# Cross-attention, causal self-attention and top-two mixture-of-experts feed-forward layer

A Trainium2 kernel in raw Bass, and a series of changes to it. Each change is traced through the code, then its result is given.

The kernel takes 4096 tokens as eight groups of four 128-row tiles, held in two lanes of buffers. Each engine but sync runs its own stream through `schedule`, whose beats of eight slots overlap the linear cross-attention of the next group, the self-attention of the current one, the gating of the previous one and the scatter of the one before that. Pool scatters each token row, with its index and gate weight, into `sorted_dram` by expert, over rows that were blanked first. In the second phase sync loads 128-row blocks into a ring of eight `rows` buffers, the tensor, scalar and vector engines run the expert layers, and Pool sends the rows back to `result_dram` by index. Counting semaphores with `wait_ge` provide the order between engines and DMAs.

## The inputs

The reference program's inputs, by name, type and shape:

~~~text
x: float32 [64, 64, 128]
ctx_1024: float32 [64, 64, 128]
mask_BxS2_ff1: float32 [64, 64]
L0_xattn_wq: float32 [128, 128]
L0_xattn_wk: float32 [128, 128]
L0_xattn_wv: float32 [128, 128]
L0_xattn_ln_gamma: float32 [128]
L0_xattn_ln_beta: float32 [128]
L0_xattn_dense_w: float32 [128, 128]
L0_xattn_dense_b: float32 [128]
L0_ffn_ln1_g: float32 [128]
L0_ffn_ln1_b: float32 [128]
L0_ffn_ln2_g: float32 [128]
L0_ffn_ln2_b: float32 [128]
L0_ffn_Wq: float32 [128, 128]
L0_ffn_bq: float32 [128]
L0_ffn_Wk: float32 [128, 128]
L0_ffn_bk: float32 [128]
L0_ffn_Wv: float32 [128, 128]
L0_ffn_bv: float32 [128]
L0_ffn_Wp: float32 [128, 128]
L0_ffn_bp: float32 [128]
L0_ffn_gate_W: float32 [128, 8]
L0_ffn_gate_b: float32 [8]
L0_ffn_exp_W1: float32 [8, 128, 512]
L0_ffn_exp_b1: float32 [8, 512]
L0_ffn_exp_W2: float32 [8, 512, 128]
L0_ffn_exp_b2: float32 [8, 128]
~~~

## The kernel

This version passes the check below. Parts that the changes do not touch are left out, as marked.

~~~python
from contextlib import ExitStack
import concourse.bass as bass
from concourse import mybir
ALU = mybir.AluOpType
ACT = mybir.ActivationFunctionType
AX = mybir.AxisListType
F32 = mybir.dt.float32
F32R = mybir.dt.float32r
BF16 = mybir.dt.bfloat16
U32 = mybir.dt.uint32
I32 = mybir.dt.int32
P = 128
LANES = (0, 1)
EPS_X = 1e-5
EPS_K = 1e-6
EPS_A = 1e-6
MASKED = -1e30
def xattn_attention_moe(nc: bass.Bass, a, out):
    B, S, D = a["x"].shape
    HEADS = 16
    HD = D // HEADS
    TILES = B * S // P
    T = 4
    N = T * P
    GROUPS = TILES // T
    E, _, H = a["L0_ffn_exp_W1"].shape
    CH = H // P
    BPT = P // S
    HG = HEADS // 2
    UNITS = 2 * T
    SCALE = float(HD) ** -0.5
    TOKENS = B * S
    ROW = D + 2
    BLOCKS = (2 * TOKENS + E * (P - 1)) // P
    SPARE = E * TOKENS
    RING = 8
    PAIRS = 2 * TOKENS
    assert D == P and BPT == 2 and HG * S == 512
    x_v = a["x"].rearrange("(g t b) s d -> g (b s) t d", t=T, b=BPT)
# ... lines 40 to 44 left out
    with ExitStack() as ctx:
        def sb(name, shape, dt=F32):
            return ctx.enter_context(nc.sbuf_tensor(name, shape, dt))
        def lanes(name, shape, dt=F32):
            return [sb(f"{name}{u}", shape, dt) for u in LANES]
        def sems(names):
            return [ctx.enter_context(nc.semaphore(n)) for n in names.split()]
        bank = [ctx.enter_context(nc.psum_tensor(f"bank{k}", [P, 512], F32)) for k in range(8)]
# ... lines 53 to 94 left out
        xpb = place[2][:, 0, :, :]
        xnT, cT, qp = (place[2][:, i, :, :].rearrange("p t d -> p (t d)") for i in (1, 2, 3))
        zed, y = [place[3][:, u, :, :] for u in LANES], [place[3][:, 2 + u, :, :] for u in LANES]
        sq = place[4][:, 0:3, :, :].rearrange("p w t d -> p w (t d)")
        vp = place[4][:, 3, :, :]
        att = place[5][:, 0:2, :, :].rearrange("p w t d -> p w (t d)")
        xa = place[5][:, 2, :, :]
        em = lanes("em", [P, T])
        em2 = sb("em2", [P, T])
        emb = sb("emb", [P, T, BPT])
        stats = sb("stats", [P, T, 6])
        mv = sb("mv", [P, T, 2])
        x_ve = sb("x_ve", [P, T])
# ... lines 108 to 167 left out
        (w_loaded, cT_ps, em2_ok, emb_ok, xpb_ok, xn_ok, kf_ok, out_ok,
         stored, xT_ok, lg_ok, cT_ok, xT_ps, k_ps, qbd_ok, q_ps, vbd_ok, v_ps, qn_ok, qT_ps, kp_ok, vn_ok,
         ks_ps, vp_ok, qr_ok, kv_ps, kvz_ok, qp_ok, au_ps, att_ok, aT_ps, aT_ok, o_ps, h_ok, hT_ps, hT_ok,
         kf_ps, qf_ps, vf_ps, km0_ok, km_ok, s_ps, mx_ok, sm_ps, p_ok, pT_ps, pT_ok, y_ok, pv_ps, yT_ps, yT_ok,
         f_ps, a_ok, aT2_ps, h2T_ok, lg_ps, consts, w_ready, res_ok, mid_ps, y2_ps, sq_ok, o2_ok, dl_ok, e_ok, mid_ok, setup, x_var, x_rstd, x1_ok,
         ss_ok, qkv_rstd, value_step, oss_ok, o_rstd, z_var, z_rstd, z_ok, zb_ok, a_var, a_rstd, xa_ok, xs_b,
         sum_ok, kn_ok, key_step, den_step, osum_ok, og_ok, zs_b, kb0_ok, rden_ok, as_b, top_ok, topi_ok, gate_step, zeroed, centred,
         picked_ok, copied_ok, rank_ps, rank_ok, slot_step, slot_ok, seen_ok, filled, blank_ok,
         count_ps, table, table_ok, moe_loaded, rT_ps, rT_ok, y2_ok, back_ok, half_ok) = sems(
            "w_loaded cT_ps em2_ok emb_ok xpb_ok xn_ok kf_ok out_ok stored "
            "xT_ok lg_ok cT_ok xT_ps k_ps qbd_ok q_ps vbd_ok v_ps qn_ok qT_ps kp_ok vn_ok ks_ps vp_ok qr_ok "
            "kv_ps kvz_ok qp_ok au_ps att_ok aT_ps aT_ok o_ps h_ok hT_ps hT_ok kf_ps qf_ps vf_ps km0_ok km_ok "
            "s_ps mx_ok sm_ps p_ok pT_ps pT_ok y_ok pv_ps yT_ps yT_ok f_ps a_ok aT2_ps h2T_ok lg_ps consts "
            "w_ready res_ok mid_ps y2_ps sq_ok o2_ok "
            "dl_ok e_ok mid_ok setup x_var x_rstd x1_ok ss_ok qkv_rstd value_step oss_ok o_rstd z_var z_rstd "
            "z_ok zb_ok a_var a_rstd xa_ok xs_b sum_ok kn_ok key_step den_step osum_ok og_ok zs_b kb0_ok "
            "rden_ok as_b top_ok topi_ok gate_step zeroed centred "
            "picked_ok copied_ok rank_ps rank_ok slot_step slot_ok seen_ok filled blank_ok "
            "count_ps table table_ok moe_loaded rT_ps rT_ok y2_ok back_ok half_ok")
        c_loaded = sems("c_loaded0 c_loaded1")
        x_loaded = sems("x_loaded0 x_loaded1")
        m_loaded = sems("m_loaded0 m_loaded1")
        scattered = sems("scattered0 scattered1")
        w1_loaded = sems("w1_loaded0 w1_loaded1 w1_loaded2 w1_loaded3")
        row_loaded = sems(" ".join(f"row_loaded{i}" for i in range(RING)))
        returned = sems(" ".join(f"returned{i}" for i in range(RING)))
        y_loaded = sems(" ".join(f"y_loaded{i}" for i in range(GROUPS)))
        def col(v):
            return v.rearrange("(p o) -> p o", o=1)
        def row(v):
            return v.rearrange("(o n) -> o n", o=1)
        def t4(ap):
            return ap.rearrange("p (t d) -> p t d", t=T)
        def over_d(ap):
            return ap.unsqueeze(2).broadcast_to([P, ap.shape[1], D])
        def over_t(ap):
            return ap.unsqueeze(1).broadcast_to([ap.shape[0], T, ap.shape[1]])
        def half(b):
            return slice(b * S, b * S + S)
# ... lines 207 to 223 left out
        def schedule(eng, opening, front, slot, finish):
            def beat(k, u):
                fixed = isinstance(k, int)
                nxt = None if fixed and k + 1 >= GROUPS else (k + 1, 1 - u)
                later = None if fixed and k + 2 >= GROUPS else (k + 2, u)
                prev = None if fixed and k < 1 else (k - 1, 1 - u)
                routed = None if fixed and k < 2 else (k - 2, u)
                for n in range(UNITS):
                    slot(n, (k, u), nxt, later, prev, routed)
            opening(0, 0)
            front(0, 0)
            opening(1, 1)
            beat(0, 0)
            beat(1, 1)
            with eng.Fori(0, GROUPS // 2 - 2) as r:
                beat(2 * r + 2, 0)
                beat(2 * r + 3, 1)
            for k in range(GROUPS - 2, GROUPS):
                beat(k, k % 2)
            finish(GROUPS - 1, 1)
        sorted_dram = nc.dram_tensor("sorted_rows", (SPARE + GROUPS * P, ROW), F32, kind="Internal").ap()
        sorted_v = sorted_dram.rearrange("(m p) c -> p m c", p=P)
        result_dram = nc.dram_tensor("result_rows", (PAIRS, D), F32, kind="Internal").ap()
        result_v = result_dram.rearrange("(j g p t) d -> g j p t d", j=2, g=GROUPS, t=T)
        send_w = [send[u][:, :, :, D + 1] for u in LANES]
        send_i = [send[u][:, :, :, D].bitcast(U32) for u in LANES]
        with nc.Block() as block:
            @block.sync
            def _(sp):
                for dst, src in weights:
                    sp.dma_start(dst, src).then_inc(w_loaded, 16)
                def load(u, group):
                    sp.dma_start(c_sb[u][:, :, :], ctx_v[group]).then_inc(c_loaded[u], 16)
                    sp.dma_start(x_sb[u][:, :, :], x_v[group]).then_inc(x_loaded[u], 16)
                    sp.dma_start(em[u][:, :], em_v[group], allow_slow_non_contiguous=True).then_inc(m_loaded[u], 16)
                for u in LANES:
                    load(u, u)
                for e in range(E):
                    sp.dma_start(w2[:, e, :, :], w2_v[e]).then_inc(moe_loaded, 16)
                    sp.dma_start(b1[:, e, :], b1_v[:, e, :], allow_slow_non_contiguous=True).then_inc(moe_loaded, 16)
                sp.dma_start(b2[:, :, :].rearrange("p e d -> p (e d)"),
                             a["L0_ffn_exp_b2"].rearrange("e d -> (e d)").rearrange("(o n) -> o n", o=1)
                             .broadcast_to([P, E * D])).then_inc(moe_loaded, 16)
                with sp.Fori(0, GROUPS // 2 - 1) as r:
                    for u in LANES:
                        k = 2 * r + u
                        sp.wait_ge(cT_ps, k + 1)
                        sp.wait_ge(em2_ok, k + 1)
                        sp.wait_ge(emb_ok, k + 1)
                        sp.wait_ge(xpb_ok, k + 1)
                        sp.wait_ge(xn_ok, k + 1)
                        load(u, k + 2)
                for u in LANES:
                    sp.wait_ge(scattered[u], GROUPS // 2 * 2 * T * 16)
                sp.wait_ge(table_ok, 1)
                def load_block(i, s):
                    turn, turn4 = (i - s) // RING, (i - s % 4) // 4
                    expert = sp.value_load(expert_of[0:1, bass.ds(i, 1)], min_val=0, max_val=E - 1)
                    place_of = sp.value_load(row_of[0:1, bass.ds(i, 1)], min_val=0, max_val=SPARE + (GROUPS - 1) * P)
                    if not (isinstance(i, int) and i < RING):
                        sp.wait_ge(returned[s], turn * 16)
                    sp.dma_start(rows[s][:, :], sorted_dram[bass.ds(place_of, P), :]).then_inc(row_loaded[s], 16)
                    if not (isinstance(i, int) and i < 4):
                        sp.wait_ge(mid_ps, 2 * i - 6)
                    sp.dma_start(w1[s % 4][:, :], a["L0_ffn_exp_W1"][bass.ds(expert, 1)].rearrange("o p h -> (o p) h"))\
                      .then_inc(w1_loaded[s % 4], 16)
# ... lines 290 to 296 left out
                for s in range(RING):
                    sp.wait_ge(returned[s], ((BLOCKS - 1 - s) // RING + 1) * 16)
                for g in range(GROUPS):
                    for j in range(2):
                        sp.dma_start(first[2 * g + j], result_v[g][j]).then_inc(y_loaded[g], 16)
                for g in range(GROUPS):
                    sp.wait_ge(out_ok, g + 1)
                    sp.dma_start(out_v[g], acc[:, g, :, :]).then_inc(stored, 16)
                sp.wait_ge(stored, 16 * GROUPS)
            @block.tensor
            def _(pe):
                F0, F1, F2 = front_bank
                def per_tile(psum, lhsT, rhs):
                    for t in range(T):
                        last = pe.matmul(t4(psum[:, :])[:, t, :], lhsT[:, t * P:t * P + P], rhs, start=True, stop=True)
                    return last
                def transposes(psum, src):
                    for t in range(T):
                        last = pe.transpose(t4(psum[:, :])[:, t, :], src[:, t, :], ident[:, :])
# ... lines 316 to 348 left out
                    for t in range(T):
                        last = pe.matmul(F0[:, t * BPT:t * BPT + BPT], kp[:, t, :], emb[:, t, :], start=True, stop=True)
                    last.then_inc(ks_ps, 1)
                def key_values(k):
                    pe.wait_ge(vp_ok, k + 1)
                    pe.wait_ge(qr_ok, k + 1)
                    for b in range(BPT):
                        for t in range(T):
                            last = pe.matmul(t4(front_bank[1 + b][:, :])[:, t, :], kp[half(b), t, :],
                                             vp[half(b), t, :], start=True, stop=True)
                    last.then_inc(kv_ps, 1)
                def linear_attention(k, part):
                    if part == 0:
                        pe.wait_ge(kvz_ok, k + 1)
                        pe.wait_ge(qp_ok, k + 1)
                    for c in range(HD + 1):
                        dst, at = (front_bank[part], c * S) if c < HD else (F2, part * S)
                        for b4 in range(4):
                            t, b = 2 * part + b4 // 2, b4 % 2
                            last = pe.matmul(dst[b4 * 32:b4 * 32 + 32, at:at + S], kvz[:, t, b, c, :],
                                             qp[:, t * P + b * S:t * P + b * S + S], start=True, stop=True)
                    last.then_inc(au_ps, 1)
# ... lines 371 to 376 left out
                    last.then_inc(aT_ps, 1)
                def dense(k):
                    pe.wait_ge(aT_ok, k + 1)
                    pe.matmul(t4(F1[:, :]), ones_r[:, :], over_t(db_hi[:, :]), start=True, stop=True)
                    pe.matmul(t4(F1[:, :]), ones_r[:, :], over_t(db_lo[:, :]), start=False, stop=True,
                              skip_group_check=True)
                    for t in range(T):
                        last = pe.matmul(t4(F1[:, :])[:, t, :], xnT[:, t * P:t * P + P], wx[:, 3, :],
                                         start=False, stop=True, skip_group_check=True)
                    last.then_inc(o_ps, 1)
                def h_T(k):
                    pe.wait_ge(h_ok, k + 1)
                    transposes(F0, hn).then_inc(hT_ps, 1)
# ... lines 390 to 395 left out
                def scores(k, u, n):
# ... lines 397 to 399 left out
                    else:
                        if n == 1:
                            pe.wait_ge(qbd_ok, 2 * k + 2)
                        pe.wait_ge(km_ok, k * (UNITS - 1) + n)
                    bank_n = score_bank[n % 2]
                    pe.matmul(bank_n[:, :], ident_bf[:, :], causal[:, :].unsqueeze(1).broadcast_to([P, HG, S]),
                              start=True, stop=False)
                    pe.matmul(bank_n[:, :], qbd[u][:, n % 2, n // 2, :], km[n % 2][:, :, :],
                              start=False, stop=True).then_inc(s_ps, 1)
                def subtract_max(k, n):
                    pe.wait_ge(mx_ok, k * UNITS + (n + 1))
                    pe.matmul(score_bank[n % 2][:, :], neg_ident[:, :],
                              mx[:, n % 2, :].unsqueeze(2).broadcast_to([P, HG, S]),
                              start=False, stop=True, skip_group_check=True).then_inc(sm_ps, 1)
                def probs_T(k, n):
                    pe.wait_ge(p_ok, k * UNITS + (n + 1))
                    for j in range(4):
                        last = pe.transpose(probT_bank[:, j * P:j * P + P], pr[:, n % 2, j * P:j * P + P], ident[:, :])
                    last.then_inc(pT_ps, 1)
                def probs_values(k, u, n):
# ... lines 420 to 425 left out
                    W = 2 * BPT * (HD + 1)
# ... lines 427 to 532 left out
                def finish(k, u):
                    y_T(k, u)
                    project_out(k)
                    ranks(k - 1)
                    a_T(k, u)
                    gate_logits(k)
                    ranks(k)
                    pe.wait_ge(seen_ok, k + 2)
                    pe.matmul(pv_bank[0:1, 320:320 + E], ones_bf[:, 0:1], seen_bf[:, :], start=True, stop=True)\
                      .then_inc(count_ps, 1)
# ... lines 543 to 546 left out
                def rows_T(i, s):
                    pe.wait_ge(row_loaded[s], ((i - s) // RING + 1) * 16)
                    if not (isinstance(i, int) and i < 2):
                        pe.wait_ge(rT_ok, i - 1)
                    pe.transpose(turned[s % 2][:, 0:P], rows[s][:, 0:D], ident[:, :]).then_inc(rT_ps, 1)
                def middle(i, s):
                    pe.wait_ge(rT_ok, i + 1)
                    pe.wait_ge(w1_loaded[s % 4], ((i - s % 4) // 4 + 1) * 16)
                    if not (isinstance(i, int) and i < 2):
                        pe.wait_ge(mid_ok, CH * (i - 1))
                    for c in range(CH):
                        last = pe.matmul(hidden[2 * (s % 2) + c // 2][:, c % 2 * P:c % 2 * P + P],
                                         w1[s % 4][:, c * P:c * P + P], hT[s % 2][:, :], start=True, stop=True)
                        if c % 2:
                            last.then_inc(mid_ps, 1)
                def output(i, s):
                    expert = pe.value_load(expert_of[0:1, bass.ds(i, 1)], min_val=0, max_val=E - 1)
                    if not (isinstance(i, int) and i < 2):
                        pe.wait_ge(y2_ok, i - 1)
                    for c in range(CH):
                        pe.wait_ge(mid_ok, CH * i + c + 1)
                        last = pe.matmul(result[s % 2][:, 0:D], mid[s % 2][:, c, :],
                                         w2[:, bass.ds(expert, 1), c, :].rearrange("p o d -> p (o d)"),
                                         start=c == 0, stop=c == CH - 1)
                    last.then_inc(y2_ps, 1)
                def block_of(i, s):
                    fixed = isinstance(i, int)
                    if not (fixed and i + 1 >= BLOCKS):
                        middle(i + 1, (s + 1) % RING)
                    if not (fixed and i + 2 >= BLOCKS):
                        rows_T(i + 2, (s + 2) % RING)
                    output(i, s)
                pe.wait_ge(table_ok, 1)
                pe.wait_ge(moe_loaded, (2 * E + 1) * 16)
                rows_T(0, 0)
                rows_T(1, 1)
                middle(0, 0)
                for i in range(2):
                    block_of(i, i)
                with pe.Fori(0, (BLOCKS - 2) // RING) as r:
# ... lines 587 to 591 left out
            def _(act):
                A = nc.scalar.activation
                F0, F1, F2 = front_bank
                def copy_cT(k):
                    act.wait_ge(cT_ps, k + 1)
                    if not (isinstance(k, int) and k == 0):
                        act.wait_ge(v_ps, k)
                    nc.scalar.copy(cT[:, :], end_bank[:, :]).then_inc(cT_ok, 1)
                def copy_xT(k):
                    act.wait_ge(xT_ps, k + 1)
                    if not (isinstance(k, int) and k == 0):
                        act.wait_ge(o_ps, k)
                    nc.scalar.copy(xnT[:, :], end_bank[:, :]).then_inc(xT_ok, 1)
                def squares(k):
                    for w, src, ready in ((1, F1, k_ps), (0, F2, q_ps), (2, F0, v_ps)):
                        act.wait_ge(ready, k + 1)
                        last = A(sq[:, w, :], src[:, :], ACT.Square)
                    last.then_inc(sq_ok, 1)
                def q_relu(k):
                    act.wait_ge(qT_ps, k + 1)
                    A(qp[:, :], F2[:, :], ACT.Relu, bias=cols[:, BX], scale=cols[:, GX]).then_inc(qr_ok, 1)
                def copy_aT(k):
                    act.wait_ge(aT_ps, k + 1)
                    for part in range(2):
                        last = nc.scalar.copy(
                            xnT[:, part * 256:part * 256 + 256].rearrange("p (b h n) -> p n b h", b=4, n=4),
                            (F2, F0)[part][:, :].rearrange("p (n b x h) -> p n b x h", n=4, b=4, x=2)[:, :, :, 0, :])
                    last.then_inc(aT_ok, 1)
                def square_o(k):
                    act.wait_ge(o_ps, k + 1)
                    A(sq[:, 0, :], F1[:, :], ACT.Square).then_inc(o2_ok, 1)
                def copy_hT(k):
                    act.wait_ge(hT_ps, k + 1)
                    A(h1T[:, :, :], t4(F0[:, :]), ACT.Identity, bias=cols[:, B1], scale=cols[:, G1]).then_inc(hT_ok, 1)
                def keys(k, u):
                    act.wait_ge(kf_ps, k + 1)
                    for g in range(2):
                        for b in range(BPT):
# ... lines 630 to 633 left out
                def exp_scores(k, n):
                    act.wait_ge(sm_ps, k * UNITS + (n + 1))
                    A(pr[:, n % 2, :], score_bank[n % 2][:, :], ACT.Exp).then_inc(p_ok, 1)
                def copy_pT(k, n):
                    act.wait_ge(pT_ps, k * UNITS + (n + 1))
                    if not (isinstance(k, int) and k * UNITS + n == 0):
                        act.wait_ge(pv_ps, k * UNITS + n)
                    nc.scalar.copy(pT[:, :, :], probT_bank[:, :].rearrange("p (j q) -> p j q", j=4)).then_inc(pT_ok, 1)
                def copy_yT(k):
                    act.wait_ge(yT_ps, k + 1)
                    nc.scalar.copy(yT[:, :], end_bank[:, :]).then_inc(yT_ok, 1)
                def copy_h2T(k):
                    act.wait_ge(aT2_ps, k + 1)
                    A(hgT[:, :, :], t4(end_bank[:, :]), ACT.Identity, bias=cols[:, B2], scale=cols[:, G2])\
                        .then_inc(h2T_ok, 1)
                def second_copy(k, u):
                    act.wait_ge(a_ok, k + 1)
                    nc.scalar.copy(send[u][:, :, 1, 0:D], send[u][:, :, 0, 0:D]).then_inc(copied_ok, 1)
                def exp_gap(k):
                    act.wait_ge(dl_ok, k + 1)
                    A(dlt[:, :], dlt[:, :], ACT.Exp).then_inc(e_ok, 1)
# ... lines 655 to 657 left out
                def front(k, u):
# ... lines 659 to 663 left out
                    keys(k, u)
                def slot(n, unit, nxt, later, prev, routed):
                    k, u = unit
                    exp_scores(k, n)
                    if nxt and n == 3:
                        q_relu(nxt[0])
                    if nxt and n == 5:
                        copy_aT(nxt[0])
                    if later and n == 7:
                        copy_cT(later[0])
                    if prev and n == 0:
                        copy_yT(prev[0])
                    copy_pT(k, n)
                    if nxt:
                        if n == 0:
                            squares(nxt[0])
                        if n == 5:
                            square_o(nxt[0])
                    if prev:
                        if n == 5:
                            copy_h2T(prev[0])
                        if n == 6:
                            second_copy(*prev)
                        if n == 7:
                            exp_gap(prev[0])
                    if later and n == 7:
                        copy_xT(later[0])
                    if nxt and n == 7:
                        copy_hT(nxt[0])
                        keys(*nxt)
                def finish(k, u):
                    copy_yT(k)
                    copy_h2T(k)
                    second_copy(k, u)
                    exp_gap(k)
                act.wait_ge(blank_ok, 1)
                for n in range(RING):
                    step = (SPARE // P + GROUPS) // RING
                    act.dma_start(sorted_v[:, n * step:n * step + step, :],
                                  blank[:, :].unsqueeze(1).broadcast_to([P, step, ROW])).then_inc(filled, 16)
                act.wait_ge(consts, 1)
                act.wait_ge(w_ready, 1)
                schedule(act, opening, front, slot, finish)
                hidden = (bank[2], bank[4], bank[5], bank[6])
                def gelu(i, s):
                    expert = act.value_load(expert_of[0:1, bass.ds(i, 1)], min_val=0, max_val=E - 1)
                    if not (isinstance(i, int) and i < 2):
                        act.wait_ge(y2_ps, i - 1)
                    for c in range(CH):
                        if c % 2 == 0:
                            act.wait_ge(mid_ps, 2 * i + c // 2 + 1)
                        A(mid[s][:, c, :], hidden[2 * s + c // 2][:, c % 2 * P:c % 2 * P + P], ACT.Gelu,
                          bias=b1[:, bass.ds(expert, 1), c]).then_inc(mid_ok, 1)
                act.wait_ge(table_ok, 1)
                act.wait_ge(moe_loaded, (2 * E + 1) * 16)
                gelu(0, 0)
                gelu(1, 1)
                with act.Fori(1, BLOCKS // 2) as r:
                    for s in range(2):
                        gelu(2 * r + s, s)
                for i in range(BLOCKS // 2 * 2, BLOCKS):
                    gelu(i, i % 2)
            @block.gpsimd
            def _(pool):
                G = nc.gpsimd
                steps = [0]
                def step(ins):
                    steps[0] += 1
                    ins.then_inc(setup, 1)
                    pool.wait_ge(setup, steps[0])
                def keep(ap, fill, compare, base, pattern, channel):
                    step(G.affine_select(out=ap, in_=ap, compare_op=compare, fill=fill, base=base,
                                         pattern=pattern, channel_multiplier=channel))
# ... lines 737 to 745 left out
                G.iota(blank[:, D:D + 1].bitcast(I32), pattern=[[0, 1]], base=PAIRS, channel_multiplier=1)\
                 .then_inc(blank_ok, 1)
                for j in range(2):
                    step(G.iota(row0[:, :, j], pattern=[[1, T]], base=j * TOKENS, channel_multiplier=T,
# ... lines 750 to 786 left out
                def qkv_scale(k):
                    pool.wait_ge(ss_ok, k + 1)
                    inv_sqrt(rs[:, :], ve[:, :], 3 * T).then_inc(qkv_rstd, 1)
                def values(k):
                    pool.wait_ge(vn_ok, k + 1)
                    pool.wait_ge(em2_ok, k + 1)
                    G.tensor_tensor(vp[:, :, :], vp[:, :, :], over_t(gamma_b[:, :]), ALU.mult).then_inc(value_step, 1)
                    pool.wait_ge(value_step, 2 * k + 1)
                    G.tensor_tensor(vp[:, :, :], vp[:, :, :], over_t(beta_b[:, :]), ALU.add).then_inc(value_step, 1)
                    pool.wait_ge(value_step, 2 * k + 2)
                    G.tensor_tensor(vp[:, :, :], vp[:, :, :], over_d(em2[:, :]), ALU.mult).then_inc(vp_ok, 1)
                def o_scale(k):
                    pool.wait_ge(oss_ok, k + 1)
                    inv_sqrt(rs[:, 0:T], ve[:, 0:T], T).then_inc(o_rstd, 1)
                def zh_scale(k):
                    pool.wait_ge(z_var, k + 1)
                    inv_sqrt(rs[:, 0:2 * T], ve[:, 0:2 * T], 2 * T).then_inc(z_rstd, 1)
                def z_bias(k, u):
                    pool.wait_ge(z_ok, k + 1)
                    G.tensor_tensor(zed[u][:, :, :], zed[u][:, :, :], over_t(bp_b[:, :]), ALU.add).then_inc(zb_ok, 1)
                def head_keys(k, u, n):
                    if n == 1:
                        pool.wait_ge(kf_ok, k + 1)
                    if not (isinstance(k, int) and k * UNITS + n < 2):
                        pool.wait_ge(s_ps, k * UNITS + (n - 1))
                    t = n // 2
                    G.tensor_tensor(km[n % 2][:, :, :],
                                    kb[u][:, n % 2, t * S:t * S + S].unsqueeze(1).broadcast_to([P, HG, S]),
                                    head8[:, :].unsqueeze(2).broadcast_to([P, HG, S]), ALU.mult).then_inc(km_ok, 1)
                def a_scale(k):
                    pool.wait_ge(a_var, k + 1)
                    inv_sqrt(e_rs[:, :], e_ve[:, :], T).then_inc(a_rstd, 1)
                def keep_residual(k, u):
                    pool.wait_ge(xa_ok, k + 1)
                    G.tensor_tensor(acc[:, k, :, :], x1[u][:, :, :], xa[:, :, :], ALU.add).then_inc(res_ok, 1)
                def scatter(k, u, j):
                    if j == 0:
                        pool.wait_ge(filled, RING * 16)
                        pool.wait_ge(slot_ok, k + 1)
                        pool.wait_ge(copied_ok, k + 1)
                    for t in range(T // 2 * (j % 2), T // 2 * (j % 2) + T // 2):
                        G.indirect_dma_start(
                            out=sorted_dram, out_offset=bass.IndirectOffsetOnAxis(ap=slot_u[u][:, j // 2, t:t + 1], axis=0),
                            in_=send[u][:, t, j // 2, :], in_offset=None).then_inc(scattered[u], 16)
                def opening(k, u):
                    x_scale(k)
# ... lines 833 to 835 left out
                    values(k)
                    o_scale(k)
                    zh_scale(k)
                    head_keys(k, u, 1)
                def slot(n, unit, nxt, later, prev, routed):
                    k, u = unit
                    for unit_n in {0: (2,), 1: (3,), 3: (6,), 4: (7,)}.get(n, ()):
                        head_keys(k, u, unit_n)
                    if prev and n == 3:
                        a_scale(prev[0])
                        keep_residual(*prev)
                    if n == 0:
                        z_bias(k, u)
                    if later and n == 5:
                        x_scale(later[0])
                    if nxt:
                        if n == 0:
                            x_and_mask(*nxt)
                        if n == 1:
                            qkv_scale(nxt[0])
                        if n == 2:
                            values(nxt[0])
                    if n == 1:
                        head_keys(k, u, 4)
                    if n == 2:
                        head_keys(k, u, 5)
                    if nxt:
                        if n == 5:
                            o_scale(nxt[0])
                        if n == 6:
                            zh_scale(nxt[0])
                        if n == 7:
                            head_keys(*nxt, 1)
                    if routed and n >= 4:
                        scatter(*routed, n - 4)
                def finish(k, u):
                    a_scale(k)
                    keep_residual(k, u)
                    for j in range(4):
                        scatter(k - 1, 1 - u, j)
                    for j in range(4):
                        scatter(k, u, j)
                schedule(pool, opening, front, slot, finish)
                def send_back(i, s):
                    pool.wait_ge(back_ok, i + 1)
                    G.indirect_dma_start(
                        out=result_dram, out_offset=bass.IndirectOffsetOnAxis(ap=rows[s][:, D:D + 1].bitcast(U32), axis=0),
                        in_=back[s % 4][:, :], in_offset=None, bounds_check=PAIRS - 1, oob_is_err=False).then_inc(returned[s], 16)
                for i in range(BLOCKS):
                    send_back(i, i % RING)
            @block.vector
            def _(dve):
                V = nc.vector
                F0, F1, F2 = front_bank
                def moments(src, st, out):
                    for t in range(T):
                        V.bn_stats(st[:, t, :], src[:, t, :])
# ... lines 893 to 895 left out
                    return last
                def normalize(dst, src, m, r):
                    for t in range(T):
                        last = V.tensor_scalar(dst[:, t, :], src[:, t, :], m[:, t, 0:1], r[:, t:t + 1],
                                               ALU.subtract, ALU.mult)
                    return last
                def x_moments(k, u):
                    dve.wait_ge(x_loaded[u], (k // 2 + 1) * 16)
                    moments(x_sb[u], stats, mv).then_inc(xs_b, 1)
                    dve.wait_ge(xs_b, k + 1)
                    V.tensor_scalar(x_ve[:, :], mv[:, :, 1], EPS_X, None, ALU.add).then_inc(x_var, 1)
                def x_normal(k, u):
                    dve.wait_ge(x_rstd, k + 1)
# ... lines 909 to 911 left out
                def mask_columns(k, u):
                    dve.wait_ge(m_loaded[u], (k // 2 + 1) * 16)
                    V.tensor_tensor(emb[:, :, :], em[u][:, :].unsqueeze(2).broadcast_to([P, T, BPT]),
                                    batch2[:, :].unsqueeze(1).broadcast_to([P, T, BPT]), ALU.mult).then_inc(emb_ok, 1)
                def qkv_sums(k):
                    dve.wait_ge(sq_ok, k + 1)
                    V.tensor_reduce(ss[:, :], sq[:, :, :].rearrange("p w (t d) -> p (w t) d", t=T), AX.X,
                                    ALU.add).then_inc(sum_ok, 1)
# ... lines 920 to 936 left out
                def key_values(k):
                    dve.wait_ge(ks_ps, k + 1)
                    V.tensor_tensor(
                        kvz[:, :, :, HD, 0:HEADS].rearrange("p t b h -> p (t b) h"),
                        F0[:, 0:T * BPT].unsqueeze(2).broadcast_to([P, T * BPT, HEADS]),
                        head16[:, :].unsqueeze(1).broadcast_to([P, T * BPT, HEADS]), ALU.mult)
                    dve.wait_ge(kv_ps, k + 1)
                    for b in range(BPT):
                        last = V.tensor_tensor(
                            kvz[:, :, b, 0:HD, 0:HEADS].rearrange("p t d h -> p t h d"),
                            front_bank[1 + b][:, :].rearrange("p (t h d) -> p t h d", t=T, h=HEADS),
                            head16[:, :].unsqueeze(1).unsqueeze(3).broadcast_to([P, T, HEADS, HD]), ALU.mult)
                    last.then_inc(kvz_ok, 1)
# ... lines 950 to 1014 left out
                def score_max(k, n):
                    dve.wait_ge(s_ps, k * UNITS + (n + 1))
                    if not (isinstance(k, int) and k * UNITS + n < 2):
                        dve.wait_ge(sm_ps, k * UNITS + (n - 1))
                    V.tensor_reduce(mx[:, n % 2, :], score_bank[n % 2][:, :].rearrange("p (h k) -> p h k", h=HG),
                                    AX.X, ALU.max).then_inc(mx_ok, 1)
                def attended(k, u, n):
                    t = n // 2
                    pv = pv_bank[:, 0:HG * 4 * (HD + 1)].rearrange("p (h b o c) -> p h b o c", h=HG, b=BPT, o=2)
                    dve.wait_ge(pv_ps, k * UNITS + (n + 1))
                    V.reciprocal(rden[:, :].rearrange("p (h o) -> p h o", o=2), pv[:, :, 0, :, HD]).then_inc(rden_ok, 1)
                    dve.wait_ge(rden_ok, k * T + (t + 1))
                    for b in range(BPT):
                        last = V.tensor_tensor(
                            y[u][half(b), t, :].rearrange("p (h o d) -> p h o d", h=HG, o=2), pv[half(b), :, b, :, 0:HD],
                            rden[half(b), :].rearrange("p (h o) -> p h o", o=2).unsqueeze(3)
                            .broadcast_to([S, HG, 2, HD]), ALU.mult)
                    last.then_inc(y_ok, 1)
# ... lines 1033 to 1078 left out
                def slots(k, u):
                    dve.wait_ge(rank_ps, k + 1)
                    V.tensor_tensor(rank[:, :, :], pv_bank[:, 288:288 + T * E].rearrange("p (t e) -> p t e", t=T),
                                    over_t(region[:, :]), ALU.add).then_inc(rank_ok, 1)
                    V.tensor_reduce(added[:, :], picked[:, :, :].rearrange("p t e -> p e t"), AX.X, ALU.add).then_inc(slot_step, 1)
                    V.tensor_scalar(row0[:, :, :], row0[:, :, :], float(N), None, ALU.add)
                    dve.wait_ge(rank_ok, k + 1)
                    V.tensor_tensor(hot[:, :, :, :].rearrange("p j t e -> p j (t e)"),
                                    hot[:, :, :, :].rearrange("p j t e -> p j (t e)"),
                                    rank[:, :, :].rearrange("p t e -> p (t e)").unsqueeze(1).broadcast_to([P, 2, T * E]),
                                    ALU.mult).then_inc(slot_step, 1)
                    dve.wait_ge(slot_step, 4 * k + 2)
                    V.tensor_tensor(seen[:, :], seen[:, :], added[:, :], ALU.add).then_inc(slot_step, 1)
                    V.tensor_reduce(slot_f[:, :, :].rearrange("p j t -> p (j t)"),
                                    hot[:, :, :, :].rearrange("p j t e -> p (j t) e"), AX.X, ALU.add).then_inc(slot_step, 1)
                    dve.wait_ge(slot_step, 4 * k + 4)
                    V.tensor_copy(slot_u[u][:, :, :], slot_f[:, :, :]).then_inc(slot_ok, 1)
                    V.tensor_copy(seen_bf[:, :], seen[:, :]).then_inc(seen_ok, 1)
                def opening(k, u):
                    x_moments(k, u)
# ... lines 1099 to 1112 left out
                def slot(n, unit, nxt, later, prev, routed):
                    k, u = unit
                    if n == 0:
                        score_max(k, 0)
                        self_values(k, u)
                    if n + 1 < UNITS:
                        score_max(k, n + 1)
                    if routed and n == 2:
                        dve.wait_ge(pv_ps, k * UNITS + n)
                        slots(*routed)
                    if n % 2 == 0 and n:
                        attended(k, u, n - 1)
                    if n == 0:
                        z_normal(k, u)
                    if prev:
# ... lines 1128 to 1168 left out
                def finish(k, u):
                    project_out(k, u)
                    slots(k - 1, 1 - u)
                    a_normal(k, u)
                    copy_logits(k)
                    top_two(k)
                    gates(k, u)
                    slots(k, u)
                def then(n):
                    dve.wait_ge(table, n)
# ... lines 1179 to 1217 left out
                V.tensor_reduce(db_sum[:, :], db_raw[:, :], AX.X, ALU.add)
                V.tensor_scalar(neg_ident[:, :], ident[:, :], -1.0, None, ALU.mult).then_inc(centred, 1)
                dve.wait_ge(centred, 1)
                V.tensor_scalar(w_sum[:, :], w_sum[:, :], -1.0 / D, None, ALU.mult)
                V.tensor_scalar(db_sum[:, :], db_sum[:, :], -1.0 / D, None, ALU.mult).then_inc(centred, 1)
                dve.wait_ge(centred, 2)
                V.tensor_tensor(wx[:, :, :], w_raw[:, :, :], w_sum[:, :].unsqueeze(2).broadcast_to([P, 4, D]), ALU.add)
                V.tensor_scalar(db_row[:, :], db_raw[:, :], db_sum[:, :], None, ALU.add).then_inc(centred, 1)
                dve.wait_ge(centred, 3)
                V.tensor_copy(db_hi[:, :], db_row[:, :]).then_inc(centred, 1)
# ... lines 1228 to 1232 left out
                def turn(i, s):
                    dve.wait_ge(rT_ps, i + 1)
                    if not (isinstance(i, int) and i < 2):
                        dve.wait_ge(mid_ps, 2 * i - 2)
                    V.tensor_scalar(hT[s % 2][:, :], turned[s % 2][:, 0:P], cols[:, G2], cols[:, B2], ALU.mult, ALU.add)\
                        .then_inc(rT_ok, 1)
                def weigh(i, s):
# ... lines 1240 to 1242 left out
                                    b2[:, bass.ds(expert, 1), :].rearrange("p o d -> p (o d)"), ALU.add).then_inc(y2_ok, 1)
                    dve.wait_ge(y2_ok, i + 1)
                    if not (isinstance(i, int) and i < 4):
                        dve.wait_ge(returned[(s + 4) % RING], ((i - 4) - (s + 4) % RING) // RING * 16 + 16)
                    V.tensor_scalar(back[s % 4][:, :], plain[s % 2][:, :], rows[s][:, D + 1:D + 2], None, ALU.mult)\
                        .then_inc(back_ok, 1)
                dve.wait_ge(moe_loaded, (2 * E + 1) * 16)
                turn(0, 0)
                turn(1, 1)
                for i in range(2):
                    turn(i + 2, i + 2)
                    weigh(i, i)
                for i in range(2, RING):
# ... lines 1256 to 1271 left out
_INS = ['x', 'ctx_1024', 'mask_BxS2_ff1', 'L0_xattn_wq', 'L0_xattn_wk', 'L0_xattn_wv', 'L0_xattn_ln_gamma',
# ... lines 1273 to 1276 left out
def kernel(**inputs):
# ... lines 1278 to 1283 left out
    for name in _INS:
        arr = _np.ascontiguousarray(inputs[name])
        arrays[f"in_{name}_dram"] = arr
        args[name] = nc.dram_tensor(f"in_{name}_dram", arr.shape, _mybir.dt.from_np(arr.dtype), kind="ExternalInput").ap()
    out = nc.dram_tensor("out_0_dram", (64, 64, 128), _mybir.dt.float32, kind="ExternalOutput").ap()
# ... lines 1289 to 1292 left out
~~~

## The check

Each version is built for the chip and then run in the instruction-level simulator with its race detector on. The run must end, and the outputs must be finite and agree with the reference within bounds. A version can fail by a data race (a PSUM bank conflict among them), a semaphore race, a deadlock, NaN or inf, wrong values, a read of memory that it has not written, or a refusal by the build. The simulator fills memory that was never written with NaN and refuses most reads of bytes that still belong to an earlier tile.

## Change 1, to the kernel above

~~~diff
--- before.py
+++ after.py
@@ -187,6 +187,7 @@
         c_loaded = sems("c_loaded0 c_loaded1")
         x_loaded = sems("x_loaded0 x_loaded1")
         m_loaded = sems("m_loaded0 m_loaded1")
+        filled = sems("filled0 filled1")
         scattered = sems("scattered0 scattered1")
         w1_loaded = sems("w1_loaded0 w1_loaded1 w1_loaded2 w1_loaded3")
         row_loaded = sems(" ".join(f"row_loaded{i}" for i in range(RING)))
@@ -242,7 +243,8 @@
                 beat(k, k % 2)
             finish(GROUPS - 1, 1)
         sorted_dram = nc.dram_tensor("sorted_rows", (SPARE + GROUPS * P, ROW), F32, kind="Internal").ap()
-        sorted_v = sorted_dram.rearrange("(m p) c -> p m c", p=P)
+        sorted_v = sorted_dram[0:SPARE, :].rearrange("(e g q p) c -> g p e q c", e=E, g=GROUPS, q=T)
+        spare_v = sorted_dram[SPARE:SPARE + GROUPS * P, :].rearrange("(m p) c -> p m c", p=P)
         result_dram = nc.dram_tensor("result_rows", (PAIRS, D), F32, kind="Internal").ap()
         result_v = result_dram.rearrange("(j g p t) d -> g j p t d", j=2, g=GROUPS, t=T)
         send_w = [send[u][:, :, :, D + 1] for u in LANES]
@@ -256,8 +258,16 @@
                     sp.dma_start(c_sb[u][:, :, :], ctx_v[group]).then_inc(c_loaded[u], 16)
                     sp.dma_start(x_sb[u][:, :, :], x_v[group]).then_inc(x_loaded[u], 16)
                     sp.dma_start(em[u][:, :], em_v[group], allow_slow_non_contiguous=True).then_inc(m_loaded[u], 16)
+                def fill(u, group):
+                    for e in range(E):
+                        sp.dma_start(sorted_v[group][:, e, :, :], blank[:, :].unsqueeze(1).broadcast_to([P, T, ROW]))\
+                          .then_inc(filled[u], 16)
                 for u in LANES:
                     load(u, u)
+                sp.wait_ge(blank_ok, 1)
+                for u in LANES:
+                    fill(u, u)
+                sp.dma_start(spare_v, blank[:, :].unsqueeze(1).broadcast_to([P, GROUPS, ROW])).then_inc(moe_loaded, 16)
                 for e in range(E):
                     sp.dma_start(w2[:, e, :, :], w2_v[e]).then_inc(moe_loaded, 16)
                     sp.dma_start(b1[:, e, :], b1_v[:, e, :], allow_slow_non_contiguous=True).then_inc(moe_loaded, 16)
@@ -273,9 +283,12 @@
                         sp.wait_ge(xpb_ok, k + 1)
                         sp.wait_ge(xn_ok, k + 1)
                         load(u, k + 2)
+                        sp.wait_ge(filled[u], (r + 1) * E * 16)
+                        fill(u, k + 2)
                 for u in LANES:
                     sp.wait_ge(scattered[u], GROUPS // 2 * 2 * T * 16)
                 sp.wait_ge(table_ok, 1)
+                sp.wait_ge(moe_loaded, (2 * E + 2) * 16)
                 def load_block(i, s):
                     turn, turn4 = (i - s) // RING, (i - s % 4) // 4
                     expert = sp.value_load(expert_of[0:1, bass.ds(i, 1)], min_val=0, max_val=E - 1)
@@ -577,7 +590,7 @@
                         rows_T(i + 2, (s + 2) % RING)
                     output(i, s)
                 pe.wait_ge(table_ok, 1)
-                pe.wait_ge(moe_loaded, (2 * E + 1) * 16)
+                pe.wait_ge(moe_loaded, (2 * E + 2) * 16)
                 rows_T(0, 0)
                 rows_T(1, 1)
                 middle(0, 0)
@@ -696,11 +709,6 @@
                     copy_h2T(k)
                     second_copy(k, u)
                     exp_gap(k)
-                act.wait_ge(blank_ok, 1)
-                for n in range(RING):
-                    step = (SPARE // P + GROUPS) // RING
-                    act.dma_start(sorted_v[:, n * step:n * step + step, :],
-                                  blank[:, :].unsqueeze(1).broadcast_to([P, step, ROW])).then_inc(filled, 16)
                 act.wait_ge(consts, 1)
                 act.wait_ge(w_ready, 1)
                 schedule(act, opening, front, slot, finish)
@@ -715,7 +723,7 @@
                         A(mid[s][:, c, :], hidden[2 * s + c // 2][:, c % 2 * P:c % 2 * P + P], ACT.Gelu,
                           bias=b1[:, bass.ds(expert, 1), c]).then_inc(mid_ok, 1)
                 act.wait_ge(table_ok, 1)
-                act.wait_ge(moe_loaded, (2 * E + 1) * 16)
+                act.wait_ge(moe_loaded, (2 * E + 2) * 16)
                 gelu(0, 0)
                 gelu(1, 1)
                 with act.Fori(1, BLOCKS // 2) as r:
@@ -819,11 +827,11 @@
                 def keep_residual(k, u):
                     pool.wait_ge(xa_ok, k + 1)
                     G.tensor_tensor(acc[:, k, :, :], x1[u][:, :, :], xa[:, :, :], ALU.add).then_inc(res_ok, 1)
+                def scatter_waits(k, u):
+                    pool.wait_ge(filled[u], ((k - u) // 2 + 1) * E * 16)
+                    pool.wait_ge(slot_ok, k + 1)
+                    pool.wait_ge(copied_ok, k + 1)
                 def scatter(k, u, j):
-                    if j == 0:
-                        pool.wait_ge(filled, RING * 16)
-                        pool.wait_ge(slot_ok, k + 1)
-                        pool.wait_ge(copied_ok, k + 1)
                     for t in range(T // 2 * (j % 2), T // 2 * (j % 2) + T // 2):
                         G.indirect_dma_start(
                             out=sorted_dram, out_offset=bass.IndirectOffsetOnAxis(ap=slot_u[u][:, j // 2, t:t + 1], axis=0),
@@ -839,6 +847,8 @@
                     head_keys(k, u, 1)
                 def slot(n, unit, nxt, later, prev, routed):
                     k, u = unit
+                    if routed and n == 4:
+                        scatter_waits(*routed)
                     for unit_n in {0: (2,), 1: (3,), 3: (6,), 4: (7,)}.get(n, ()):
                         head_keys(k, u, unit_n)
                     if prev and n == 3:
@@ -871,8 +881,10 @@
                 def finish(k, u):
                     a_scale(k)
                     keep_residual(k, u)
+                    scatter_waits(k - 1, 1 - u)
                     for j in range(4):
                         scatter(k - 1, 1 - u, j)
+                    scatter_waits(k, u)
                     for j in range(4):
                         scatter(k, u, j)
                 schedule(pool, opening, front, slot, finish)
@@ -1246,7 +1258,7 @@
                         dve.wait_ge(returned[(s + 4) % RING], ((i - 4) - (s + 4) % RING) // RING * 16 + 16)
                     V.tensor_scalar(back[s % 4][:, :], plain[s % 2][:, :], rows[s][:, D + 1:D + 2], None, ALU.mult)\
                         .then_inc(back_ok, 1)
-                dve.wait_ge(moe_loaded, (2 * E + 1) * 16)
+                dve.wait_ge(moe_loaded, (2 * E + 2) * 16)
                 turn(0, 0)
                 turn(1, 1)
                 for i in range(2):
~~~

The blanking of sorted_dram moves from the scalar queue to the sync queue, one group at a time on filled[u], with the spare rows filled once on moe_loaded. Two things are to be checked: whether every row that scatter writes has been blanked before it and is never blanked after it, and whether the raised moe_loaded counts match the DMAs issued and cover spare_v before load_block reads it.

`sorted_v[group]` takes T * P = 512 rows out of each expert's TOKENS = 4096, so `fill(u, group)` blanks expert rows from 512 * group on with E DMAs. A slot is the rank in `pv_bank` plus `region`, and `seen` carries the counts of earlier groups. A group has N = 512 tokens, so group k writes expert rows below 512 * (k + 1).

`scatter_waits` waits for `filled[u]` at `((k - u) // 2 + 1) * E * 16`, and the wait of group k - 1 stood earlier in Pool's stream, so fills 0 to k have landed. Sync starts a lane's next fill only after `sp.wait_ge(filled[u], (r + 1) * E * 16)`, which keeps each threshold exact. Later fills begin at expert row 512 * (k + 1), so none of them blanks a scattered row.

`moe_loaded` receives E loads of `w2`, E of `b1`, one of `b2` and one of `spare_v`. That is (2 * E + 2) * 16, the number in all four waits. The sync wait stands ahead of `load_block`, and only the full sum meets it.

Verdict: it passes the check.

Result: the version passed the check.

## Change 2, on top of change 1

This one passes the check and is taken as given; a later change starts from it.

~~~diff
--- before.py
+++ after.py
@@ -172,7 +172,7 @@
          f_ps, a_ok, aT2_ps, h2T_ok, lg_ps, consts, w_ready, res_ok, mid_ps, y2_ps, sq_ok, o2_ok, dl_ok, e_ok, mid_ok, setup, x_var, x_rstd, x1_ok,
          ss_ok, qkv_rstd, value_step, oss_ok, o_rstd, z_var, z_rstd, z_ok, zb_ok, a_var, a_rstd, xa_ok, xs_b,
          sum_ok, kn_ok, key_step, den_step, osum_ok, og_ok, zs_b, kb0_ok, rden_ok, as_b, top_ok, topi_ok, gate_step, zeroed, centred,
-         picked_ok, copied_ok, rank_ps, rank_ok, slot_step, slot_ok, seen_ok, filled, blank_ok,
+         picked_ok, copied_ok, rank_ps, rank_ok, slot_step, slot_ok, seen_ok, blank_ok,
          count_ps, table, table_ok, moe_loaded, rT_ps, rT_ok, y2_ok, back_ok, half_ok) = sems(
             "w_loaded cT_ps em2_ok emb_ok xpb_ok xn_ok kf_ok out_ok stored "
             "xT_ok lg_ok cT_ok xT_ps k_ps qbd_ok q_ps vbd_ok v_ps qn_ok qT_ps kp_ok vn_ok ks_ps vp_ok qr_ok "
@@ -182,7 +182,7 @@
             "dl_ok e_ok mid_ok setup x_var x_rstd x1_ok ss_ok qkv_rstd value_step oss_ok o_rstd z_var z_rstd "
             "z_ok zb_ok a_var a_rstd xa_ok xs_b sum_ok kn_ok key_step den_step osum_ok og_ok zs_b kb0_ok "
             "rden_ok as_b top_ok topi_ok gate_step zeroed centred "
-            "picked_ok copied_ok rank_ps rank_ok slot_step slot_ok seen_ok filled blank_ok "
+            "picked_ok copied_ok rank_ps rank_ok slot_step slot_ok seen_ok blank_ok "
             "count_ps table table_ok moe_loaded rT_ps rT_ok y2_ok back_ok half_ok")
         c_loaded = sems("c_loaded0 c_loaded1")
         x_loaded = sems("x_loaded0 x_loaded1")
~~~

## Change 3, on top of change 2

~~~diff
--- before.py
+++ after.py
@@ -288,7 +288,6 @@
                 for u in LANES:
                     sp.wait_ge(scattered[u], GROUPS // 2 * 2 * T * 16)
                 sp.wait_ge(table_ok, 1)
-                sp.wait_ge(moe_loaded, (2 * E + 2) * 16)
                 def load_block(i, s):
                     turn, turn4 = (i - s) // RING, (i - s % 4) // 4
                     expert = sp.value_load(expert_of[0:1, bass.ds(i, 1)], min_val=0, max_val=E - 1)
~~~

The sync engine no longer waits for moe_loaded before its first load_block. Two things are to be checked: whether a remaining wait orders the spare_v fill before any load_block read that reaches the spare rows, and whether the waits on scattered and table_ok cover all other fills and scatters of sorted_dram that load_block reads.

The `spare_v` fill is issued on the sync queue ahead of the `Fori` loop. `fill(0, 2)` follows on that queue at r = 0, and at r = 1 sync itself waits for `filled[0]` at 2 * E * 16, which includes all of it. Both have 128 as slowest dimension on either side, so each spreads over all 16 DMA engines. The Trainium skill's page "DMA: Bandwidth & Descriptors" states that an engine consumes a ring in order and that its semaphore increment lands only after every earlier write from that engine. So the spare rows have landed before sync reaches `load_block`.

`scattered[u]` is awaited at GROUPS // 2 * 2 * T * 16 = 512: four groups per lane, eight DMAs each. Pool issued them behind `scatter_waits`, whose last threshold, 4 * E * 16, counts every fill of the lane. `table_ok` precedes the loads of `expert_of` and `row_of`. The engines that use `w2`, `b1` and `b2` keep their own waits at (2 * E + 2) * 16.

Verdict: it passes the check.

Result: the version passed the check.

## Change 4, to the kernel above

~~~diff
--- before.py
+++ after.py
@@ -1118,7 +1118,6 @@
                     if n + 1 < UNITS:
                         score_max(k, n + 1)
                     if routed and n == 2:
-                        dve.wait_ge(pv_ps, k * UNITS + n)
                         slots(*routed)
                     if n % 2 == 0 and n:
                         attended(k, u, n - 1)
~~~

The vector engine no longer waits for pv_ps at k * UNITS + n before it calls slots for the routed group. Two things are to be checked: whether no tensor-engine matmul can write pv_bank while slots reads its columns from 288 on, and whether the rank_ps wait inside slots by itself orders the writes of those columns before that read.

`attended` takes the sums of `probs_values` from `pv_bank` columns 0 to 287, since HG * 4 * (HD + 1) = 288. `slots` reads columns from 288 on of the same bank. At n == 2 the call just ahead of it is `score_max(k, 3)`, which waits for `s_ps` at k * UNITS + 4 and `sm_ps` at k * UNITS + 2. The latter shows that `subtract_max` of unit 1 has ended. Its `exp_scores`, `probs_T`, `copy_pT` and `probs_values` follow, each behind the one before. So the tensor engine can be writing unit 1 into `pv_bank` while `slots` reads, and `attended(k, u, 1)`, which waits for that `pv_ps` count, comes only after `slots`.

The `rank_ps` wait belongs to the routed group k - 2. It orders the rank columns, but it says nothing of later writes to columns 0 to 287. The Trainium skill's page "PSUM — Partial Sum Buffer" makes a bank within a quadrant the unit of collision, disjoint columns included. The read of `pv_bank` is unordered against that write, and a chip could return corrupted ranks.

Verdict: it fails with a data race.

Result: the version failed with a data race.

~~~text
PsumBankConflict: PSUM bank conflict (core 0): DVE READ(bank3) and the earlier PE WRITE(bank3) both use PSUM bank 3, partitions 0-31, and nothing orders them: the earlier instruction is PE instruction #649 and engine DVE is only synchronized with PE instructions through #645. Two engines may not access one 2048-byte PSUM bank within the same 32-partition quadrant at the same time, reads included and whether or not their bytes overlap (here partitions 0-127 on PE and 0-127 on DVE): the bank is one single-ported RAM per partition and the hardware does not arbitrate. On trn2 the NEFF runs to completion and NRT reports TRAINIUM_NC_ERROR_TYPE_PSUM_COLLISION (NRT_EXEC_COMPLETED_WITH_ERR, code 1004), a colliding read can return corrupted data and a colliding Activation or DVE write is mostly dropped; measured for every pairing of a PE write, an Activation read or write and a DVE read or write in one block, clean across quadrants and across banks. Order the two with a semaphore wait, or put them on different banks. (neuron-cc's scheduler fences such pairs, in a pass concourse does not run; Tile serializes the accesses to each PSUM bank.)
[cut]
~~~
